# Issue throttling and completion semaphores of the indirect row dispatch and gather DMAs in a routed-expert kernel

A Trainium2 kernel in raw Bass, reviewed for correctness before it was run.

## The reference

~~~python
import numpy as np
import jax
import jax.numpy as jnp
def _softmax(x, axis=-1):
    return jax.nn.softmax(x, axis=axis)
def _gelu(x):
    return jax.nn.gelu(x, approximate=True)
def _silu(x):
    return jax.nn.silu(x)
def _sigmoid(x):
    return jax.nn.sigmoid(x)
def _layernorm(x, axis=-1, eps=1e-05):
    m = jnp.mean(x, axis=axis, keepdims=True)
    v = jnp.var(x, axis=axis, keepdims=True)
    return (x - m) / jnp.sqrt(v + eps)
def _scatter_add(tgt, idx, src, axis=0):
    return tgt.at[idx].add(src)
def _segment_sum(src, seg, n):
    return jax.ops.segment_sum(src, seg, n)
kernel_name = 'mk_recurrent_d1_jaxref_r8_b58ba0'
def setup_inputs(seed: int=0):
    np.random.seed(seed)
    _w = jnp.asarray
    def _L0_attn_setup():
        import jax, jax.numpy as jnp
        import numpy as np
        EMBED_DIM = 256
        NUM_HEADS = 32
        HEAD_DIM = EMBED_DIM // NUM_HEADS
        BATCH = 2
        SEQ_LEN = 256
        key = jax.random.key(seed)
        ks = jax.random.split(key, 5)
        scale = 1.0 / np.sqrt(EMBED_DIM)
        x = jax.random.normal(ks[0], (BATCH, SEQ_LEN, EMBED_DIM), dtype=jnp.float32)
        Wq = jax.random.normal(ks[1], (EMBED_DIM, EMBED_DIM), dtype=jnp.float32) * scale
        Wk = jax.random.normal(ks[2], (EMBED_DIM, EMBED_DIM), dtype=jnp.float32) * scale
        Wv = jax.random.normal(ks[3], (EMBED_DIM, EMBED_DIM), dtype=jnp.float32) * scale
        Wo = jax.random.normal(ks[4], (EMBED_DIM, EMBED_DIM), dtype=jnp.float32) * scale
        return {'x': x, 'Wq': Wq, 'Wk': Wk, 'Wv': Wv, 'Wo': Wo}
    _L0_attn_in = _L0_attn_setup()
    def _L0_ffn_setup():
        import jax, jax.numpy as jnp
        import numpy as np
        N_GROUP = 8
        TOPK_GROUP = 3
        TOP_K = 6
        ROUTED_SCALE = 1.0
        key = jax.random.key(seed)
        ks = jax.random.split(key, 8)
        B, S, H, I, E = (2, 256, 256, 128, 32)
        SI = 2 * I
        s = 0.02
        return {'hidden_states': jax.random.normal(ks[0], (B, S, H), jnp.float32), 'gate_weight': jax.random.normal(ks[1], (E, H), jnp.float32) * s, 'w1': jax.random.normal(ks[2], (E, I, H), jnp.float32) * s, 'w2': jax.random.normal(ks[3], (E, H, I), jnp.float32) * s, 'w3': jax.random.normal(ks[4], (E, I, H), jnp.float32) * s, 'sw1': jax.random.normal(ks[5], (SI, H), jnp.float32) * s, 'sw2': jax.random.normal(ks[6], (H, SI), jnp.float32) * s, 'sw3': jax.random.normal(ks[7], (SI, H), jnp.float32) * s}
    _L0_ffn_in = _L0_ffn_setup()
    _d = {'L0_attn_x': _L0_attn_in['x'], 'L0_attn_Wq': _L0_attn_in['Wq'], 'L0_attn_Wk': _L0_attn_in['Wk'], 'L0_attn_Wv': _L0_attn_in['Wv'], 'L0_attn_Wo': _L0_attn_in['Wo'], 'L0_ffn_gate_weight': _L0_ffn_in['gate_weight'], 'L0_ffn_w1': _L0_ffn_in['w1'], 'L0_ffn_w2': _L0_ffn_in['w2'], 'L0_ffn_w3': _L0_ffn_in['w3'], 'L0_ffn_sw1': _L0_ffn_in['sw1'], 'L0_ffn_sw2': _L0_ffn_in['sw2'], 'L0_ffn_sw3': _L0_ffn_in['sw3']}
    _x0 = _d['L0_attn_x']
    _d['L0_attn_x'] = jax.random.normal(jax.random.fold_in(jax.random.key(seed), 1), (8, 512, 256), dtype=_x0.dtype)
    del _x0
    return _d
def reference(L0_attn_x, L0_attn_Wq, L0_attn_Wk, L0_attn_Wv, L0_attn_Wo, L0_ffn_gate_weight, L0_ffn_w1, L0_ffn_w2, L0_ffn_w3, L0_ffn_sw1, L0_ffn_sw2, L0_ffn_sw3):
    def _L0_attn_ref(x, Wq, Wk, Wv, Wo):
        import jax, jax.numpy as jnp
        import numpy as np
        EMBED_DIM = 256
        NUM_HEADS = 32
        HEAD_DIM = EMBED_DIM // NUM_HEADS
        BATCH = 2
        SEQ_LEN = 256
        q = jnp.einsum('bse,ef->bsf', x, Wq)
        k = jnp.einsum('bse,ef->bsf', x, Wk)
        v = jnp.einsum('bse,ef->bsf', x, Wv)
        qT = jnp.swapaxes(q, 1, 2)
        kT = jnp.swapaxes(k, 1, 2)
        vT = jnp.swapaxes(v, 1, 2)
        attn_scores = jnp.einsum('bes,bfs->bef', qT, kT) / np.sqrt(HEAD_DIM)
        attn_weights = jax.nn.softmax(attn_scores, axis=-1)
        attn_output = jnp.einsum('bef,bfs->bes', attn_weights, vT)
        attn_output = jnp.swapaxes(attn_output, 1, 2)
        return jnp.einsum('bse,ef->bsf', attn_output, Wo)
    def _L0_ffn_ref(hidden_states, gate_weight, w1, w2, w3, sw1, sw2, sw3):
        import jax, jax.numpy as jnp
        import numpy as np
        N_GROUP = 8
        TOPK_GROUP = 3
        TOP_K = 6
        ROUTED_SCALE = 1.0
        B, S, H = hidden_states.shape
        x = hidden_states.reshape(-1, H)
        T = x.shape[0]
        E = gate_weight.shape[0]
        logits = x.astype(jnp.float32) @ gate_weight.astype(jnp.float32).T
        scores = jax.nn.softmax(logits, axis=-1)
        per_group = E // N_GROUP
        group_scores = scores.reshape(T, N_GROUP, per_group).max(axis=-1)
        _, group_idx = jax.lax.top_k(group_scores, TOPK_GROUP)
        group_mask = jax.nn.one_hot(group_idx, N_GROUP, dtype=scores.dtype).sum(axis=1)
        score_mask = jnp.repeat(group_mask, per_group, axis=1)
        tmp_scores = jnp.where(score_mask > 0, scores, 0.0)
        topk_weight, topk_idx = jax.lax.top_k(tmp_scores, TOP_K)
        topk_weight = topk_weight / (topk_weight.sum(axis=-1, keepdims=True) + 1e-20)
        topk_weight = topk_weight * ROUTED_SCALE
        combine = jnp.zeros((T, E), scores.dtype).at[jnp.arange(T)[:, None], topk_idx].add(topk_weight)
        def body(acc, ws):
            ew1, ew2, ew3, ce = ws
            h = jax.nn.silu(x @ ew1.T) * (x @ ew3.T)
            return (acc + ce[:, None] * (h @ ew2.T), None)
        y, _ = jax.lax.scan(body, jnp.zeros_like(x), (w1, w2, w3, combine.T))
        shared = jax.nn.silu(x @ sw1.T) * (x @ sw3.T) @ sw2.T
        return (y + shared).reshape(B, S, H)
    x = L0_attn_x
    xn = _layernorm(x, axis=-1)
    s = _L0_attn_ref(xn, L0_attn_Wq, L0_attn_Wk, L0_attn_Wv, L0_attn_Wo)
    g = _silu(_L0_ffn_ref(xn, L0_ffn_gate_weight, L0_ffn_w1, L0_ffn_w2, L0_ffn_w3, L0_ffn_sw1, L0_ffn_sw2, L0_ffn_sw3))
    x = x + s * g
    return x
_drawn_inputs = setup_inputs
def setup_inputs(seed=0):
    import zlib
    import numpy as np
    out = dict(_drawn_inputs(seed))
    spreads = {}
    factors = {'L0_attn_Wq': 7.196,
     'L0_attn_Wk': 7.267,
     'L0_attn_Wv': 7.167,
     'L0_attn_Wo': 7.189,
     'L0_ffn_gate_weight': 8.0,
     'L0_ffn_w1': 8.0,
     'L0_ffn_w2': 8.0,
     'L0_ffn_w3': 8.0,
     'L0_ffn_sw1': 7.606,
     'L0_ffn_sw2': 7.551,
     'L0_ffn_sw3': 7.53}
    for name, (base, spread) in spreads.items():
        noise = np.random.default_rng([zlib.crc32(name.encode()), seed]).standard_normal(out[name].shape)
        drawn = base * np.exp(spread * noise) if base else spread * noise
        out[name] = jnp.asarray(drawn.astype(out[name].dtype))
    for name, factor in factors.items():
        out[name] = (out[name] * factor).astype(out[name].dtype)
    return out
~~~

## The kernel before

This version passed the check below.

Parts that the change does not touch are left out, as marked.

~~~python
from contextlib import ExitStack
import numpy as np
import concourse.bass as bass
from concourse import mybir
ALU = mybir.AluOpType
ACT = mybir.ActivationFunctionType
F32 = mybir.dt.float32
BF16 = mybir.dt.bfloat16
F16 = mybir.dt.float16
I32 = mybir.dt.int32
AX_X = mybir.AxisListType.X
P = 128
B, S, H = 8, 512, 256
T = B * S
TILES = T // P
TB = S // P
HC = H // P
E, I, SI = 32, 128, 256
GROUPS, TOP_GROUPS, TOP_K = 8, 3, 6
PER_GROUP = E // GROUPS
HEAD_DIM = 8
SCALE = 1.0 / float(np.sqrt(HEAD_DIM))
EPS = 1e-5
XN_RING = 3
FLIGHT = 3
BATCH_ROWS = TB * TOP_K
WEXP = HC * 2 * I + H
EB = E // B
HALF = EB // 2
X_UP, W_UP = 256.0, 64.0
PARTS = ((0, 0), (0, 1), (1, 0))
SLOT_TILES = T * TOP_K // P + E
PAIRS, DEEP = SLOT_TILES // 2, 6
RING = 2 * DEEP
HELD = 12
GATHERS = TILES * TOP_K
GATHER_PAIRS = GATHERS // 2
BEHIND = 4 * DEEP
SLOTS = SLOT_TILES * P
def registers(nc, engine, table, at, n, most):
    return nc.values_load_multi_w_load_instructions(
        table[0:1, bass.ds(at, n)], engines=[engine], min_val=0, max_val=most,
        skip_runtime_bounds_check_because="the tables' entries are bounded where they are computed")[1]
def in_steps(*stages):
    for s in range(min(-lead for _, lead, _ in stages), max(n - lead for _, lead, n in stages)):
        for stage, lead, n in stages:
            if 0 <= s + lead < n:
                stage(s + lead)
def gated_attention_moe(nc, x, wq, wk_, wvT, wo, gwT, wexp, sw13T, sw2T, out):
    with ExitStack() as ctx:
        def sb(name, shape, dt=F32):
            return ctx.enter_context(nc.sbuf_tensor(name, shape, dt))
        def sem(name):
            return ctx.enter_context(nc.semaphore(name))
        def sems(name, n):
            return [sem(f"{name}{i}") for i in range(n)]
        slots_d = nc.dram_tensor("slots_d", [SLOTS, H], F32).ap()
        ysh_d = nc.dram_tensor("ysh_d", [T, H], F32).ap()
        table_d = nc.dram_tensor("table_d", [2 * P], I32).ap()
        x_b, ysh_b = (a.rearrange("(b t p) c -> b p t c", t=TB, p=P) for a in (x, ysh_d))
        x_t, ysh_t, out_t = (a.rearrange("(t p) c -> t p c", p=P) for a in (x, ysh_d, out))
        w_all = sb("w_all", [P, E * WEXP])
        s_all = sb("s_all", [P, TILES * H])
        places = {"at": 0}
        early = sb("early", [P, 9632])
        def carve(n, dt=F32):
            places["at"] += n
            v = early[:, places["at"] - n:places["at"]]
            return v if dt == F32 else v.bitcast(dt)
        def chunks(v, c=HC):
            return v.rearrange("p (c n) -> p c n", c=c)
        xn = [chunks(carve(TB * H), TB) for _ in range(XN_RING)]
        xnT = [chunks(carve(HC * S)) for _ in range(2)]
        w_q, w_k, w_vT, w_o, sw2 = (chunks(carve(HC * H)) for _ in range(5))
        raw_at = (2 * TB * H, 2 * HC * S + XN_RING * TB * H + 5 * HC * H)
        raw_last = [early[:, at:at + HALF * WEXP].rearrange("p (e c) -> p e c", e=HALF) for at in raw_at]
        sw13_raw = w_all[:, (E - 2) * WEXP:(E - 2) * WEXP + 2 * HC * SI]
        sw13 = sb("sw13", [P, 2, 2, HC, SI], F16)
        xnT16 = sb("xnT16", [P, 2, HC, S], F16)
        g_w = sb("g_w", [P, HC, E])
        pad = sb("pad", [P, H])
        ident = sb("ident", [P, P])
        tri = sb("tri", [P, P], BF16)
        ones = sb("ones", [P, P], BF16)
        work = sb("work", [P, 9 * 512 + 1024])
        def part(at, n, c=None):
            return chunks(work[:, at:at + n], c) if c else work[:, at:at + n]
        g_s, a_s, p_s, r_s, m_s = (part(512 * k, 512, HC) for k in range(5))
        silu_s = [part(2560 + 512 * k, 512) for k in range(2)]
        hT_s = part(3584, 1024, HC)
        y_s = part(4608, 1024, TB)
        mx, nmx, rsum, rinv = (sb(n, [P, HC]) for n in ("mx", "nmx", "rsum", "rinv"))
        slot = part(0, RING * H, RING)
        at = RING * H
        xT = [part(at + 2 * H * k, 2 * H).bitcast(F16).rearrange("p (s h c n) -> p s h c n", s=2, h=2, c=HC)
              for k in range(2)]
# ... lines 97 to 101 left out
        assert at <= work.shape[1]
        gath = early[:, 0:RING * H].rearrange("p (k c) -> p k c", k=RING)
        at = raw_at[0] + HALF * WEXP
        w_off = early[0:1, at:at + SLOT_TILES].bitcast(I32)
        assert RING * H <= at and at + SLOT_TILES <= XN_RING * TB * H + HC * S
        at = XN_RING * TB * H + HC * S
        y_e = early[:, at:at + RING * H].rearrange("p (k c) -> p k c", k=DEEP)
        at += RING * H
        x_l, ysh_l, g_l, o_l = ([early[:, at + (2 * n + k) * H:at + (2 * n + k + 1) * H] for k in range(2)] for n in range(4))
        assert at + 8 * H <= places["at"] + HALF * WEXP
# ... lines 112 to 116 left out
        cnt_et, inc_et, pos, wts = gt, eq, pref, scores
        by_rank = carve(BATCH_ROWS * E)
        sel16 = sb("sel16", [P, full], BF16)
        restart = sb("restart", [P, full])
        restart4 = sb("restart4", [P, full])
        restart8 = sb("restart8", [P, gfull])
        top8 = sb("top8", [P, TB, 8])
        row1, row2, row3 = (sb(n, [P, TB]) for n in ("row1", "row2", "row3"))
        slot_at = sb("slot_at", [P, GATHERS], I32)
        wk = sb("wk", [P, GATHERS])
        first = sb("first", [P, E])
        grown, moved = (sb(n, [P, E, 1 + TB]) for n in ("grown", "moved"))
        stay = early[:, places["at"] - BATCH_ROWS * E - 5 * gfull:places["at"] - BATCH_ROWS * E].rearrange(
            "p (e t) -> p e t", e=E)
        steps = sb("steps", [P, 1 + full])
        grown_i = by_rank[:, 0:full].bitcast(I32)
        step_et, fresh, apart = (by_rank[:, k * full:(k + 1) * full] for k in range(1, 4))
        ends = by_rank[:, 4 * full:5 * full + 1]
        start_et = apart
        at = places["at"] - BATCH_ROWS * E - 5 * gfull - 7 * full
        older = early[:, at:at + E * (1 + TB)]
        pairs = early[:, at + 3 * full:at + 5 * full]
        gain = sb("gain", [P, 2])
        tile_i = sb("tile_i", [P, 2], I32)
        tile_row = sb("tile_row", [P, 2])
        expert, expert_i = sb("expert", [P, 2]), sb("expert_i", [P, 2], I32)
        table = sb("table", [P, 2], I32)
        stats = sb("stats", [P, TB, 6])
        mv = sb("mv", [P, TB, 2])
        var, std, rough, newt, rstd = (sb(n, [P, TB]) for n in ("var", "std", "rough", "newt", "rstd"))
        ps = ctx.enter_context(nc.psum_tensor("ps", [P, 8, 512], F32))
        s_const = sem("s_const")
        s_w = sem("s_w")
        s_gw = sem("s_gw")
        s_wexp = sem("s_wexp")
        s_wlast = sem("s_wlast")
        s_whi = sem("s_whi")
        s_wlo = sem("s_wlo")
        s_x = sems("s_x", B)
        s_stats = sem("s_stats")
        s_ln = sem("s_ln")
        s_var = sem("s_var")
        s_warm = sem("s_warm")
        s_std = sem("s_std")
        s_xn = sem("s_xn")
        s_xt_ps = sem("s_xt_ps")
        s_xt = sem("s_xt")
        s_xthi = sem("s_xthi")
        s_xtlo = sem("s_xtlo")
        s_sw_raw = sem("s_sw_raw")
        s_swhi, s_swlo = sem("s_swhi"), sem("s_swlo")
        s_lg_ps = sem("s_lg_ps")
        s_lg = sem("s_lg")
        s_chain = sem("s_chain")
        s_shift = sem("s_shift")
        s_exp = sem("s_exp")
        s_sel = sem("s_sel")
        s_cnt = sem("s_cnt")
        s_pos = sem("s_pos")
        s_slots = sem("s_slots")
        s_wk = sem("s_wk")
        s_table = sem("s_table")
        s_table_d = sem("s_table_d")
        s_tables = sem("s_tables")
        s_pads = sems("s_pads", B)
        s_disp = sems("s_disp", FLIGHT)
        s_g_ps, s_a_ps, s_s_ps, s_r_ps, s_m_ps = (sem(f"s_{n}_ps") for n in "gasrm")
        s_g, s_a, s_p, s_r, s_m = (sem(f"s_{n}") for n in "gaprm")
        s_ab_ps = sem("s_ab_ps")
        s_silu = sem("s_silu")
        s_h = sem("s_h")
        s_y_ps = sem("s_y_ps")
        s_y = sem("s_y")
        s_at_ps = sem("s_at_ps")
        s_at = sem("s_at")
        s_mx = sem("s_mx")
        s_nmx = sem("s_nmx")
        s_ex = sem("s_ex")
        s_ri = sem("s_ri")
        s_ysh = sems("s_ysh", 2)
        s_slot = sems("s_slot", DEEP)
        s_eT_ps, s_eab_ps, s_ehT_ps, s_ey_ps = (sem(n) for n in ("s_eT_ps", "s_eab_ps", "s_ehT_ps", "s_ey_ps"))
        s_eThi, s_eT, s_esilu, s_eh = (sem(n) for n in ("s_eThi", "s_eT", "s_esilu", "s_eh"))
        s_ehThi, s_ehT, s_ey = (sem(n) for n in ("s_ehThi", "s_ehT", "s_ey"))
        s_store = sems("s_store", DEEP)
        s_gath = sems("s_gath", RING)
        s_xl, s_yshl, s_out = (sems(n, 2) for n in ("s_xl", "s_yshl", "s_out"))
        s_acc, s_gate, s_sg, s_o = (sem(n) for n in ("s_acc", "s_gate", "s_sg", "s_o"))
        def turned_half(v, n):
            return v[:, :, 2 * n * P:(2 * n + 2) * P]
        def turned_psum(n):
            return chunks(ps[:, 2 + n, :])
        def count_bank(b):
            return 2 if b == 0 else 5
        def weights_of(b, low):
            return w16[:, b * (EB * 2 * WEXP):(b + 1) * (EB * 2 * WEXP)].rearrange(
                "p (e c) -> p e c", e=EB)[:, :, low * WEXP:(low + 1) * WEXP]
        def raw_weights(b):
            return w_all[:, (b + 1) * (EB * WEXP):(b + 2) * (EB * WEXP)].rearrange("p (e c) -> p e c", e=EB)
        def up(p):
            return ps[:, 2 + p % 2, :].rearrange("p (h w n) -> p h w n", h=2, w=2)
        def rows_of(b):
            return s_all[:, b * TB * H:(b + 1) * TB * H]
        block = ctx.enter_context(nc.Block())
        ENG = mybir.EngineType
        @block.sync
        def _(sp):
            def load_x(b):
                sp.dma_start(rows_of(b).rearrange("p (t c) -> p t c", c=H), x_b[b]).then_inc(s_x[b], 16)
            for b in range(2):
                load_x(b)
            for dst, src in ((w_k, wk_), (w_q, wq), (sw2, sw2T), (w_o, wo), (w_vT, wvT)):
                sp.dma_start(dst, src.rearrange("(c p) n -> p c n", p=P)).then_inc(s_w, 16)
            sp.wait_ge(s_const, 2)
            at = 0
            for b in range(B):
                to = (b + 1) * BATCH_ROWS + E
                if b >= 2:
                    sp.wait_ge(s_sel, b - 1)
                    load_x(b)
                sp.dma_start(slots_d[at * P:to * P].rearrange("(n p) c -> p n c", p=P),
                             pad[:].unsqueeze(1).to_broadcast([P, to - at, H])).then_inc(s_pads[b], 16)
                at = to
            sp.wait_ge(s_table, 1)
            for f in range(FLIGHT):
                sp.wait_ge(s_disp[f], 16 * (BATCH_ROWS // FLIGHT) * (B - 2))
            sp.wait_ge(s_at, 2 * (B - 1))
            for k in range(2):
                at = ((B - 1) * EB + k * HALF) * WEXP
                sp.dma_start(raw_last[k], wexp[:, at:at + HALF * WEXP].rearrange("p (e c) -> p e c", e=HALF)).then_inc(
                    s_wlast, 16)
            with nc.allow_non_contiguous_dma(reason="a small table"):
                sp.dma_start(table_d.rearrange("(c p) -> p c", p=P), table[:]).then_inc(s_table_d, 16)
            sp.wait_ge(s_table_d, 16)
            sp.dma_start(w_off, table_d[0:SLOT_TILES].unsqueeze(0)).then_inc(s_tables, 16)
            sp.wait_ge(s_tables, 16)
            for f in range(FLIGHT):
                sp.wait_ge(s_disp[f], 16 * (BATCH_ROWS // FLIGHT) * B)
            sp.wait_ge(s_at, 2 * B)
            for k in range(2):
                sp.wait_ge(s_ysh[k], 16 * (B // 2))
            sp.wait_ge(s_wlo, B + 1)
            def rows_of_pair(p):
                return slots_d[p * (2 * P):(p + 1) * (2 * P), :].rearrange("(h p) c -> p h c", p=P)
            def load_slots(p):
                k = p % DEEP
                if p >= DEEP:
                    sp.wait_ge(s_eT_ps, p - DEEP + 1)
                sp.dma_start(slot[:, 2 * k:2 * k + 2, :], rows_of_pair(p)).then_inc(s_slot[k], 16)
            def store_y(p):
                sp.wait_ge(s_ey, p + 1)
                sp.dma_start(rows_of_pair(p), y_e[:, p % DEEP, :].rearrange("p (h c) -> p h c", h=2)).then_inc(
                    s_store[p % DEEP], 16)
            def load_shared(q):
                if q % 3 == 2:
                    t = q // 3
                    if t >= 2:
                        sp.wait_ge(s_acc, t * TOP_K - 2 * TOP_K + 1)
                    sp.dma_start(ysh_l[t % 2], ysh_t[t]).then_inc(s_yshl[t % 2], 16)
            def load_x_again(q):
                if q % 3 == 0:
                    t = q // 3
                    if t >= 2:
                        sp.wait_ge(s_o, t - 1)
                    sp.dma_start(x_l[t % 2], x_t[t]).then_inc(s_xl[t % 2], 16)
            def store_out(q):
                if q % 3 == 0:
                    t = q // 3
                    sp.wait_ge(s_o, t + 1)
                    sp.dma_start(out_t[t], o_l[t % 2]).then_inc(s_out[t % 2], 16)
            in_steps((store_y, -2, PAIRS), (load_slots, DEEP, PAIRS), (load_shared, -BEHIND + DEEP, GATHER_PAIRS),
                     (load_x_again, -BEHIND, GATHER_PAIRS), (store_out, -BEHIND - DEEP, GATHER_PAIRS))
            for k in range(2):
                sp.wait_ge(s_out[k], 16 * (TILES // 2))
        @block.gpsimd
        def _(pool):
            pool.memset(ident[:], 0.0).then_inc(s_const, 1)
            pool.memset(pad[:], 0.0).then_inc(s_const, 1)
            pool.memset(tri[:], 1.0).then_inc(s_const, 1)
            pool.memset(ones[:], 1.0).then_inc(s_const, 1)
            for r in (restart, restart4, restart8):
                pool.memset(r[:], 1.0).then_inc(s_const, 1)
            pool.iota(tile_i[:], pattern=[[P * P, 2]], base=0, channel_multiplier=P).then_inc(s_const, 1)
            pool.wait_ge(s_const, 8)
            pool.affine_select(out=ident[:], in_=ident[:], compare_op=ALU.not_equal, fill=1.0,
                               base=0, pattern=[[-1, P]], channel_multiplier=1).then_inc(s_const, 1)
            pool.affine_select(out=tri[:], in_=tri[:], compare_op=ALU.is_gt, fill=0.0,
                               base=0, pattern=[[1, P]], channel_multiplier=-1).then_inc(s_const, 1)
            for r, n in ((restart, E), (restart4, TB), (restart8, GROUPS)):
                pool.memset(r[:].rearrange("p (t e) -> p t e", e=n)[:, :, 0:1], 0.0).then_inc(s_const, 1)
            for b in range(B):
                pool.wait_ge(s_xn, b * TB + TB)
                pool.wait_ge(s_slots, b + 1)
                pool.wait_ge(s_pads[b], 16)
                for t in range(TB):
                    for k in range(TOP_K):
                        at = b * BATCH_ROWS + t * TOP_K + k
                        if at >= FLIGHT:
                            pool.wait_ge(s_disp[at % FLIGHT], 16 * (at // FLIGHT))
                        pool.indirect_dma_start(slots_d[:, :], bass.IndirectOffsetOnAxis(ap=slot_at[:, at:at + 1], axis=0),
                                                xn[b % XN_RING][:, t, :], None, bounds_check=SLOTS - 1,
                                                oob_is_err=False).then_inc(s_disp[at % FLIGHT], 16)
            stored = 0
            for t in range(TILES):
                complete = min(-(-((t + 1) * TOP_K + E - 1) // 2), PAIRS)
                for pair in range(stored, complete):
                    pool.wait_ge(s_store[pair % DEEP], 16 * (pair // DEEP + 1))
                stored = complete
                for k in range(TOP_K):
                    at = t * TOP_K + k
                    if at >= RING:
                        pool.wait_ge(s_acc, at - RING + 1)
                    if at >= FLIGHT:
                        pool.wait_ge(s_gath[(at - FLIGHT) % RING], 16 * ((at - FLIGHT) // RING) + 16)
                    pool.indirect_dma_start(gath[:, at % RING, :], None, slots_d[:, :],
                                            bass.IndirectOffsetOnAxis(ap=slot_at[:, at:at + 1], axis=0),
                                            bounds_check=SLOTS - 1, oob_is_err=False).then_inc(s_gath[at % RING], 16)
        @block.scalar
        def _(act):
            act.dma_start(g_w[:], gwT.rearrange("(c p) n -> p c n", p=P)).then_inc(s_gw, 16)
            act.dma_start(sw13_raw.rearrange("p (w c n) -> p w c n", w=2, c=HC),
                          sw13T.rearrange("w (c p) n -> p w c n", p=P)).then_inc(s_sw_raw, 16)
            def root(b):
                act.wait_ge(s_var, b + 1)
                act.activation(std[:], var[:], ACT.Sqrt).then_inc(s_std, 1)
            def turned(b):
                for n in range(2):
                    act.wait_ge(s_xt_ps, b * 2 + n + 1)
                    act.activation(turned_half(xnT[b % 2], n), turned_psum(n), ACT.Copy).then_inc(s_xt, 1)
            def gate_scores(b):
                act.wait_ge(s_lg_ps, b + 1)
                if b >= 1:
                    act.wait_ge(s_shift, b)
                act.activation(logits, ps[:, 4, 0:full], ACT.Copy).then_inc(s_lg, 1)
                for n in range(2):
                    act.activation(turned_half(xnT16[:, 0], n), turned_psum(n), ACT.Copy, scale=X_UP).then_inc(s_xthi, 1)
                act.wait_ge(s_shift, b + 1)
                act.activation(expd, shifted, ACT.Exp).then_inc(s_exp, 1)
            def high_weights(b):
                act.wait_ge(s_wexp, b * 16 + 16)
                if b >= 1:
                    act.wait_ge(s_wlo, b)
                act.activation(weights_of(b, 0), raw_weights(b), ACT.Copy, scale=W_UP).then_inc(s_whi, 1)
            def high_weights_last():
                act.wait_ge(s_wlast, 32)
                act.wait_ge(s_wlo, B - 1)
                for k in range(2):
                    act.activation(weights_of(B - 1, 0)[:, k * HALF:(k + 1) * HALF], raw_last[k], ACT.Copy,
                                   scale=W_UP).then_inc(s_whi, 1)
            def gram(b):
                act.wait_ge(s_g_ps, b * HC + HC)
                act.activation(g_s, chunks(ps[:, 0, :]), ACT.Copy).then_inc(s_g, 1)
            def batch(b):
                last = b == B - 1
                if not last:
                    act.dma_start(w_all[:, (b + 1) * (EB * WEXP):(b + 2) * (EB * WEXP)],
                                  wexp[:, b * (EB * WEXP):(b + 1) * (EB * WEXP)]).then_inc(s_wexp, 16)
                act.wait_ge(s_a_ps, b + 1)
                act.activation(a_s, chunks(ps[:, 1, :]), ACT.Copy).then_inc(s_a, 1)
                for m in range(HC):
                    act.wait_ge(s_ab_ps, b * HC + m + 1)
                    act.activation(silu_s[m], ps[:, 4 + 2 * m, :], ACT.Silu, scale=1.0 / (X_UP * W_UP)).then_inc(s_silu, 1)
                if not last:
                    turned(b + 1)
                act.wait_ge(s_nmx, b + 1)
                for c in range(HC):
                    act.activation(p_s[:, c, :], ps[:, 0, c * H:(c + 1) * H], ACT.Exp, bias=nmx[:, c:c + 1],
                                   scale=SCALE, accum_out=rsum[:, c:c + 1]).then_inc(s_ex, 1)
                if last:
                    high_weights_last()
                else:
                    gate_scores(b + 1)
                for n in range(2):
                    if n == 0 and b >= 1:
                        act.wait_ge(s_ysh[(b - 1) % 2], 16 * ((b - 1) // 2) + 16)
                    act.wait_ge(s_y_ps, b * 2 + n + 1)
                    act.activation(y_s[:, 2 * n:2 * n + 2, :],
                                   ps[:, 6 + n, :].rearrange("p (t c) -> p t c", c=H), ACT.Copy).then_inc(s_y, 1)
                    if n == 0:
# ... lines 396 to 455 left out
        def _(pe):
            pe.wait_ge(s_const, 13)
            pe.wait_ge(s_gw, 16)
            def turn(b):
                for n in range(2):
# ... lines 461 to 465 left out
                    for t in range(2):
                        for c in range(HC):
                            mm = pe.transpose(ps[:, 2 + n, (c * 2 + t) * P:(c * 2 + t + 1) * P],
                                              xn[b % XN_RING][:, 2 * n + t, c * P:(c + 1) * P], ident[:])
                    mm.then_inc(s_xt_ps, 1)
            def gate(b):
# ... lines 472 to 504 left out
            def gram(b, m):
                for t in range(TB):
                    mm = pe.matmul(ps[:, 0, m * H:(m + 1) * H], xn[b % XN_RING][:, t, m * P:(m + 1) * P],
                                   xn[b % XN_RING][:, t, :], start=(t == 0), stop=(t == TB - 1))
                mm.then_inc(s_g_ps, 1)
            def batch(b):
# ... lines 511 to 566 left out
            def turn_rows(p):
                if p >= 1:
                    pe.wait_ge(s_eT, p)
                pe.wait_ge(s_slot[p % DEEP], p // DEEP * 16 + 16)
                for h in range(2):
                    for c in range(HC):
                        mm = pe.transpose(ps[:, 0, (h * HC + c) * P:(h * HC + c + 1) * P],
                                          slot[:, 2 * (p % DEEP) + h, c * P:(c + 1) * P], ident[:])
                mm.then_inc(s_eT_ps, 1)
            def hidden(p):
                hold(p)
                pe.wait_ge(s_eT, p + 1)
                if p >= 2:
                    pe.wait_ge(s_eh, p - 1)
                for h in range(2):
                    for n, (x_low, w_low) in enumerate(PARTS):
                        for k in range(HC):
                            mm = pe.matmul(ps[:, 2 + p % 2, h * 2 * I:(h + 1) * 2 * I], xT[p % 2][:, x_low, h, k, :],
                                           w16[:, bass.ds(at_weights[2 * p + h] + w_low * WEXP + k * 2 * I, 2 * I)],
                                           start=(n == 0 and k == 0), stop=(n == 2 and k == HC - 1))
                mm.then_inc(s_eab_ps, 1)
            def turn_hidden(p):
                pe.wait_ge(s_eh, p + 1)
                if p >= 2:
                    pe.wait_ge(s_ehT, p - 1)
                for h in range(2):
                    mm = pe.transpose(ps[:, 4 + p % 2, h * P:(h + 1) * P], h_e[p % 2][:, h, :], ident[:])
                mm.then_inc(s_ehT_ps, 1)
            def expert_out(p):
                pe.wait_ge(s_ehT, p + 1)
                if p >= 2:
                    pe.wait_ge(s_ey, p - 1)
                for h in range(2):
                    for n, (h_low, w_low) in enumerate(PARTS):
                        mm = pe.matmul(ps[:, 6 + p % 2, h * H:(h + 1) * H], hT_e[p % 2][:, h_low, h, :],
                                       w16[:, bass.ds(at_weights[2 * p + h] + w_low * WEXP + HC * 2 * I, H)],
                                       start=(n == 0), stop=(n == 2))
                mm.then_inc(s_ey_ps, 1)
            in_steps((turn_hidden, 0, PAIRS), (expert_out, -1, PAIRS), (turn_rows, 3, PAIRS), (hidden, 2, PAIRS))
        @block.vector
        def _(dve):
            LN_STEPS = 8
            def normal(b):
                base = b * LN_STEPS
                dve.wait_ge(s_x[b], 16)
                for t in range(TB):
                    dve.bn_stats(stats[:, t, :], rows_of(b)[:, t * H:(t + 1) * H]).then_inc(s_stats, 1)
                dve.wait_ge(s_stats, b * TB + TB)
                for t in range(TB):
                    ins = dve.bn_aggr(mv[:, t, :], stats[:, t, :])
                ins.then_inc(s_ln, 1)
                dve.wait_ge(s_ln, base + 1)
                dve.tensor_scalar(var[:], mv[:, :, 1], EPS, None, ALU.add).then_inc(s_var, 1)
                dve.wait_ge(s_std, b + 1)
                dve.reciprocal(rough[:], std[:]).then_inc(s_ln, 1)
                dve.wait_ge(s_ln, base + 2)
                dve.tensor_tensor(newt[:], rough[:], rough[:], ALU.mult).then_inc(s_ln, 1)
                dve.wait_ge(s_ln, base + 3)
                dve.tensor_tensor(newt[:], newt[:], var[:], ALU.mult).then_inc(s_ln, 1)
                dve.wait_ge(s_ln, base + 4)
                dve.tensor_scalar(newt[:], newt[:], -0.5, 1.5, ALU.mult, ALU.add).then_inc(s_ln, 1)
                dve.wait_ge(s_ln, base + 5)
                dve.tensor_tensor(rstd[:], rough[:], newt[:], ALU.mult).then_inc(s_ln, 3)
                dve.wait_ge(s_ln, base + LN_STEPS)
                if b >= XN_RING:
                    for f in range(FLIGHT):
                        dve.wait_ge(s_disp[f], 16 * (BATCH_ROWS // FLIGHT) * (b - XN_RING + 1))
                    dve.wait_ge(s_g_ps, (b - XN_RING + 1) * HC)
                for t in range(TB):
                    dve.tensor_scalar(xn[b % XN_RING][:, t, :], rows_of(b)[:, t * H:(t + 1) * H],
                                      mv[:, t, 0:1], rstd[:, t:t + 1], ALU.subtract, ALU.mult).then_inc(s_xn, 1)
            links = {"n": 0}
            def then(ins):
                links["n"] += 1
                ins.then_inc(s_chain, 1)
                dve.wait_ge(s_chain, links["n"])
            def by(v, n):
                return v.rearrange("p (t e) -> p t e", e=n)
            def spread(v, n):
                return v.unsqueeze(2).to_broadcast([P, v.shape[1], n])
            def every_tile(v):
                return v.unsqueeze(1).to_broadcast([P, TB, E])
            def choose(vals, n, k, above, same, prefix, chosen, again):
                for t in range(TB):
                    ins = dve.max(top8[:, t, :], vals[:, t * n:(t + 1) * n])
                then(ins)
                kth = top8[:, :, k - 1:k].to_broadcast([P, TB, n])
                dve.tensor_tensor(by(above, n), by(vals, n), kth, ALU.is_gt)
                then(dve.tensor_tensor(by(same, n), by(vals, n), kth, ALU.is_equal))
                dve.tensor_reduce(row1[:], by(above, n), AX_X, ALU.add)
                then(dve.tensor_tensor_scan(prefix, again, same, 0.0, ALU.mult, ALU.add))
                then(dve.tensor_tensor(by(prefix, n), by(prefix, n), spread(row1[:], n), ALU.add))
                then(dve.scalar_tensor_tensor(prefix, prefix, float(k), same, ALU.is_le, ALU.mult))
                then(dve.tensor_tensor(chosen, above, prefix, ALU.add))
            def route(b):
                dve.wait_ge(s_lg, b + 1)
                then(dve.tensor_reduce(row1[:], by(logits, E), AX_X, ALU.max))
                dve.tensor_tensor(by(shifted, E), by(logits, E), spread(row1[:], E), ALU.subtract).then_inc(s_shift, 1)
                for n in range(2):
                    dve.wait_ge(s_xthi, b * 2 + n + 1)
                    dve.scalar_tensor_tensor(turned_half(xnT16[:, 1], n), turned_psum(n), X_UP, turned_half(xnT16[:, 0], n),
                                             ALU.mult, ALU.subtract).then_inc(s_xtlo, 1)
                dve.wait_ge(s_exp, b + 1)
                then(dve.tensor_reduce(row2[:], by(expd, E), AX_X, ALU.add))
                then(dve.reciprocal(row3[:], row2[:]))
                then(dve.tensor_tensor(by(scores, E), by(expd, E), spread(row3[:], E), ALU.mult))
                then(dve.tensor_reduce(gs, scores.rearrange("p (n g) -> p n g", g=PER_GROUP), AX_X, ALU.max))
                choose(gs, GROUPS, TOP_GROUPS, ggt, geq, gpref, gsel, restart8[:])
                then(dve.tensor_tensor(masked.rearrange("p (n g) -> p n g", g=PER_GROUP),
                                       scores.rearrange("p (n g) -> p n g", g=PER_GROUP),
                                       gsel.unsqueeze(2).to_broadcast([P, gfull, PER_GROUP]), ALU.mult))
                choose(masked, E, TOP_K, gt, eq, pref, sel, restart[:])
                dve.tensor_copy(sel16[:], sel).then_inc(s_sel, 1)
            def place(b):
                def by_expert(v):
                    return v.rearrange("p (e t) -> p e t", t=TB)
                def by_tile(v):
                    return v.rearrange("p (e t) -> p t e", t=TB)
                dve.memset(stay[:, :, 0:1], 0.0)
                dve.wait_ge(s_cnt, b + 1)
                then(dve.tensor_copy(by_tile(cnt_et), by(ps[:, count_bank(b), 0:full], E)))
                then(dve.tensor_tensor_scan(inc_et, restart4[:], cnt_et, 0.0, ALU.mult, ALU.add))
                then(dve.tensor_tensor(by_expert(inc_et), by_expert(inc_et), spread(first[:], TB), ALU.add))
                dve.tensor_tensor(start_et, inc_et, cnt_et, ALU.subtract)
                dve.tensor_copy(first[:], by_expert(inc_et)[:, :, TB - 1])
                then(dve.tensor_scalar(grown_i, inc_et, float(P - 1), None, ALU.add))
                dve.tensor_tensor(by(pos, E), by(ps[:, count_bank(b), full:2 * full], E), by_tile(start_et),
                                  ALU.add).then_inc(s_pos, 1)
                then(dve.tensor_scalar(grown_i, grown_i, -P, None, ALU.bitwise_and))
                then(dve.tensor_copy(grown[:, :, 1:], by_expert(grown_i)))
                then(dve.tensor_tensor(by_expert(step_et), grown[:, :, 1:], grown[:, :, 0:TB], ALU.subtract))
                dve.tensor_scalar(stay[:, :, 1:], by_expert(step_et), -1.0 / P, 1.0, ALU.mult, ALU.add)
# ... lines 699 to 719 left out
                then(ins)
                dve.tensor_scalar(slot_at[:, b * BATCH_ROWS:(b + 1) * BATCH_ROWS].rearrange("p (t k) -> p t k", k=TOP_K),
                                  top8[:, :, 0:TOP_K], -1.0, None, ALU.add).then_inc(s_slots, 1)
                for c in range(2):
# ... lines 724 to 728 left out
            def weigh(b):
                to = wk[:, b * BATCH_ROWS:(b + 1) * BATCH_ROWS]
                ranked = by_rank.rearrange("p (t k e) -> p t k e", t=TB, k=TOP_K)
                def every_rank(v):
# ... lines 733 to 801 left out
            def sums(q):
# ... lines 803 to 807 left out
                for at in (2 * q, 2 * q + 1):
                    if at >= 1:
                        dve.wait_ge(s_acc, at)
                    dve.wait_ge(s_gath[at % RING], 16 * (at // RING) + 16)
                    dve.scalar_tensor_tensor(ps[:, 1, 0:H], gath[:, at % RING, :], wk[:, at:at + 1],
                                             ysh_l[k] if at % TOP_K == 0 else ps[:, 1, 0:H], ALU.mult, ALU.add).then_inc(s_acc, 1)
                if q % 3 == 1 and t >= 1:
# ... lines 815 to 841 left out
def kernel(L0_attn_x, L0_attn_Wq, L0_attn_Wk, L0_attn_Wv, L0_attn_Wo, L0_ffn_gate_weight, L0_ffn_w1, L0_ffn_w2,
# ... lines 843 to 860 left out
    a["sw2T"] = lay(np.asarray(L0_ffn_sw2).T)
    nc = bacc.Bacc("TRN2", target_bir_lowering=False, num_devices=1)
    aps = [nc.dram_tensor(f"in_{n}", v.shape, mybir.dt.from_np(v.dtype), kind="ExternalInput").ap() for n, v in a.items()]
    out = nc.dram_tensor("out", (T, H), F32, kind="ExternalOutput").ap()
# ... lines 865 to 868 left out
~~~

## The change

The Pool engine used to keep at most three indirect DMAs in flight, both when scattering normalised rows into `slots_d` and when gathering expert outputs back. The change removes that throttle so that Pool can issue a whole batch of scatters without stalling, and so that gathers are limited only by the `RING` of buffers. Dispatch completions are now spread over twelve semaphores, two scatters of a batch on each. The consumers in the sync and vector programs wait for per-batch totals on all twelve.

~~~diff
--- before.py
+++ after.py
@@ -21,9 +21,9 @@
 HEAD_DIM = 8
 SCALE = 1.0 / float(np.sqrt(HEAD_DIM))
 EPS = 1e-5
 XN_RING = 3
-FLIGHT = 3
+DISPS = 12
 BATCH_ROWS = TB * TOP_K
 WEXP = HC * 2 * I + H
 EB = E // B
 HALF = EB // 2
@@ -178,9 +178,9 @@
         s_table = sem("s_table")
         s_table_d = sem("s_table_d")
         s_tables = sem("s_tables")
         s_pads = sems("s_pads", B)
-        s_disp = sems("s_disp", FLIGHT)
+        s_disp = sems("s_disp", DISPS)
         s_g_ps, s_a_ps, s_s_ps, s_r_ps, s_m_ps = (sem(f"s_{n}_ps") for n in "gasrm")
         s_g, s_a, s_p, s_r, s_m = (sem(f"s_{n}") for n in "gaprm")
         s_ab_ps = sem("s_ab_ps")
         s_silu = sem("s_silu")
@@ -237,10 +237,10 @@
                 sp.dma_start(slots_d[at * P:to * P].rearrange("(n p) c -> p n c", p=P),
                              pad[:].unsqueeze(1).to_broadcast([P, to - at, H])).then_inc(s_pads[b], 16)
                 at = to
             sp.wait_ge(s_table, 1)
-            for f in range(FLIGHT):
-                sp.wait_ge(s_disp[f], 16 * (BATCH_ROWS // FLIGHT) * (B - 2))
+            for f in range(DISPS):
+                sp.wait_ge(s_disp[f], 16 * (BATCH_ROWS // DISPS) * (B - 2))
             sp.wait_ge(s_at, 2 * (B - 1))
             for k in range(2):
                 at = ((B - 1) * EB + k * HALF) * WEXP
                 sp.dma_start(raw_last[k], wexp[:, at:at + HALF * WEXP].rearrange("p (e c) -> p e c", e=HALF)).then_inc(
@@ -249,10 +249,10 @@
                 sp.dma_start(table_d.rearrange("(c p) -> p c", p=P), table[:]).then_inc(s_table_d, 16)
             sp.wait_ge(s_table_d, 16)
             sp.dma_start(w_off, table_d[0:SLOT_TILES].unsqueeze(0)).then_inc(s_tables, 16)
             sp.wait_ge(s_tables, 16)
-            for f in range(FLIGHT):
-                sp.wait_ge(s_disp[f], 16 * (BATCH_ROWS // FLIGHT) * B)
+            for f in range(DISPS):
+                sp.wait_ge(s_disp[f], 16 * (BATCH_ROWS // DISPS) * B)
             sp.wait_ge(s_at, 2 * B)
             for k in range(2):
                 sp.wait_ge(s_ysh[k], 16 * (B // 2))
             sp.wait_ge(s_wlo, B + 1)
@@ -310,13 +310,11 @@
                 pool.wait_ge(s_pads[b], 16)
                 for t in range(TB):
                     for k in range(TOP_K):
                         at = b * BATCH_ROWS + t * TOP_K + k
-                        if at >= FLIGHT:
-                            pool.wait_ge(s_disp[at % FLIGHT], 16 * (at // FLIGHT))
                         pool.indirect_dma_start(slots_d[:, :], bass.IndirectOffsetOnAxis(ap=slot_at[:, at:at + 1], axis=0),
                                                 xn[b % XN_RING][:, t, :], None, bounds_check=SLOTS - 1,
-                                                oob_is_err=False).then_inc(s_disp[at % FLIGHT], 16)
+                                                oob_is_err=False).then_inc(s_disp[at % DISPS], 16)
             stored = 0
             for t in range(TILES):
                 complete = min(-(-((t + 1) * TOP_K + E - 1) // 2), PAIRS)
                 for pair in range(stored, complete):
@@ -325,10 +323,8 @@
                 for k in range(TOP_K):
                     at = t * TOP_K + k
                     if at >= RING:
                         pool.wait_ge(s_acc, at - RING + 1)
-                    if at >= FLIGHT:
-                        pool.wait_ge(s_gath[(at - FLIGHT) % RING], 16 * ((at - FLIGHT) // RING) + 16)
                     pool.indirect_dma_start(gath[:, at % RING, :], None, slots_d[:, :],
                                             bass.IndirectOffsetOnAxis(ap=slot_at[:, at:at + 1], axis=0),
                                             bounds_check=SLOTS - 1, oob_is_err=False).then_inc(s_gath[at % RING], 16)
         @block.scalar
@@ -628,10 +624,10 @@
                 dve.wait_ge(s_ln, base + 5)
                 dve.tensor_tensor(rstd[:], rough[:], newt[:], ALU.mult).then_inc(s_ln, 3)
                 dve.wait_ge(s_ln, base + LN_STEPS)
                 if b >= XN_RING:
-                    for f in range(FLIGHT):
-                        dve.wait_ge(s_disp[f], 16 * (BATCH_ROWS // FLIGHT) * (b - XN_RING + 1))
+                    for f in range(DISPS):
+                        dve.wait_ge(s_disp[f], 16 * (BATCH_ROWS // DISPS) * (b - XN_RING + 1))
                     dve.wait_ge(s_g_ps, (b - XN_RING + 1) * HC)
                 for t in range(TB):
                     dve.tensor_scalar(xn[b % XN_RING][:, t, :], rows_of(b)[:, t * H:(t + 1) * H],
                                       mv[:, t, 0:1], rstd[:, t:t + 1], ALU.subtract, ALU.mult).then_inc(s_xn, 1)
~~~

## The check

The check is the build for the chip, then a run in the instruction-level simulator with its race detector on. The run must end, and the outputs must be finite and agree with the reference within bounds. The ways it can end:

A. it passes
B. a data race: two accesses to the same memory (SBUF, PSUM or DRAM) that nothing orders, a PSUM bank conflict among them
C. a semaphore race: a wait that different increments can meet, or an increment or clear that is not ordered with a wait and can change what the wait sees
D. deadlock or hang: instructions wait on each other for ever, whether the build finds the cycle, the simulator stops, or the run times out
E. NaN or inf turns up in an output or on the way
F. wrong values: finite, but they differ from the reference by more than the check allows
G. a read of memory that was never written or still holds another tile's data, or an access out of bounds
H. the build refuses the kernel: no space, an operand or instruction that the hardware rules do not allow, or a check of the builder such as low-precision accumulation
I. the chip stops the program with an error

## The review, before the run

**Counting.** `BATCH_ROWS` is 24, so `BATCH_ROWS // DISPS` is 2 with no remainder, and a batch starts at a multiple of 12. Each `s_disp[f]` therefore gains exactly 32 per batch and 256 in all. The final wait `16 * (BATCH_ROWS // DISPS) * B` is 256, every increment there is, so it can be met in only one way. No total is unreachable, so there is no deadlock. Nine more semaphores fit.

**Gathers.** The throttle on `s_gath[(at - FLIGHT) % RING]` is gone, but `pool.wait_ge(s_acc, at - RING + 1)` remains. The vector engine raises `s_acc` for entry `at - 12` only after waiting on `s_gath` for that same entry. Each `s_gath` semaphore thus has one DMA in flight, and its `gath` slot has been read before reuse. `gath` overlays the `xn` ring. The first gather waits for `s_store`, which follows the sync program's full 256 wait. This part is safe.

**Scatter destinations.** Slots are distinct and padding is awaited with `s_pads[b]`. Several scatters already overlapped before, and because the slots are distinct, more of them add no new write conflict.

**Dispatch semaphores.** This deserves the least trust. The removed line `pool.wait_ge(s_disp[at % FLIGHT], 16 * (at // FLIGHT))` did two jobs. It limited the flight, and it ordered each increment of a semaphore after the previous DMA on that semaphore. An intermediate threshold therefore identified particular DMAs.

Now Pool's only waits before batch b are `s_xn`, `s_slots` and `s_pads[b]`. None of them says that batch b-1 has finished reading. The only link back is that `s_xn` for batch b follows `normal(b)`, which waits for batches up to b-3.

Take the sync wait `16 * (BATCH_ROWS // DISPS) * (B - 2)`, which is 192 and is meant to say that batches 0 to 5 are done. `s_disp[0]` carries at = 120 and 132 of batch 5, 144 and 156 of batch 6, and 168 and 180 of batch 7.

The last `normal` is `normal(7)`, which waits for 32 * 5 = 160, that is batches 0 to 4. Nothing makes batch 6 wait for batch 5. If DMA 132 has posted 15 of its 16 increments and DMA 144 has posted one, the count is 192 and the wait passes. `s_table` gives no protection, since it comes with the last placement, when batches 6 and 7 may already be issued.

The Trainium skill's DMA page states that completion is not FIFO per issuing engine. It also says that two in-flight DMAs sharing a semaphore can satisfy a threshold before the earlier one has landed. One Pool queue therefore does not repair this.

The guarded memory is real. `raw_last[0]` starts at `2 * TB * H`, the first column of `xn[2]`, which batch 5 uses because 5 % 3 = 2. An early pass lets the weight load overwrite rows that scatter 132 is still reading.

The wait in `normal(b)`, 32 * (b - 2), has the same form. It is ambiguous if `place(b-2)` precedes it in the vector program. That order lies in omitted lines, but the sync wait is enough on its own.

**How it would show.** Simulated timing may well complete DMAs in order, so values may come out right. A race detector that checks which increments can meet a wait should object to the sync wait at 192, or earlier to `normal`. It could instead be reported as a data race on `xn`. It passes only if the detector assumes that DMAs of one queue complete in order. The existing per-batch `s_x` and `s_pads` semaphores suggest it does not.

**Numerics, shapes, layouts.** These are unchanged, with no new operands.

Chances: A 14%, B 9%, C 72%, D 1%, E 0.5%, F 1.5%, G 1%, H 0.5%, I 0.5%.

Forecast: C

## The result

The version failed with a semaphore race.

~~~text
SemaphoreRace: DVE (I-17092) waits for semaphore $149 s_disp0 >= 32, which can be met by Pool (I-771) (incremented it to 16), Pool (I-807) (incremented it to 32) and also by Pool (I-921) (incremented it to 80), Pool (I-957) (incremented it to 96): on hardware the wait may pass after either.
~~~

## The repair

A later version passed the same check. Against the failing version:

~~~diff
--- before.py
+++ after.py
@@ -16,19 +16,19 @@
 TB = S // P
 HC = H // P
 E, I, SI = 32, 128, 256
 GROUPS, TOP_GROUPS, TOP_K = 8, 3, 6
 PER_GROUP = E // GROUPS
 HEAD_DIM = 8
 SCALE = 1.0 / float(np.sqrt(HEAD_DIM))
 EPS = 1e-5
 XN_RING = 3
-DISPS = 12
+COUNTS = 12
 BATCH_ROWS = TB * TOP_K
 WEXP = HC * 2 * I + H
 EB = E // B
 HALF = EB // 2
 X_UP, W_UP = 256.0, 64.0
 PARTS = ((0, 0), (0, 1), (1, 0))
 SLOT_TILES = T * TOP_K // P + E
 PAIRS, DEEP = SLOT_TILES // 2, 6
 RING = 2 * DEEP
@@ -173,19 +173,19 @@
         s_sel = sem("s_sel")
         s_cnt = sem("s_cnt")
         s_pos = sem("s_pos")
         s_slots = sem("s_slots")
         s_wk = sem("s_wk")
         s_table = sem("s_table")
         s_table_d = sem("s_table_d")
         s_tables = sem("s_tables")
         s_pads = sems("s_pads", B)
-        s_disp = sems("s_disp", DISPS)
+        s_disp = [sems(f"s_disp{r}_", COUNTS) for r in range(XN_RING)]
         s_g_ps, s_a_ps, s_s_ps, s_r_ps, s_m_ps = (sem(f"s_{n}_ps") for n in "gasrm")
         s_g, s_a, s_p, s_r, s_m = (sem(f"s_{n}") for n in "gaprm")
         s_ab_ps = sem("s_ab_ps")
         s_silu = sem("s_silu")
         s_h = sem("s_h")
         s_y_ps = sem("s_y_ps")
         s_y = sem("s_y")
         s_at_ps = sem("s_at_ps")
         s_at = sem("s_at")
@@ -232,32 +232,33 @@
             for b in range(B):
                 to = (b + 1) * BATCH_ROWS + E
                 if b >= 2:
                     sp.wait_ge(s_sel, b - 1)
                     load_x(b)
                 sp.dma_start(slots_d[at * P:to * P].rearrange("(n p) c -> p n c", p=P),
                              pad[:].unsqueeze(1).to_broadcast([P, to - at, H])).then_inc(s_pads[b], 16)
                 at = to
             sp.wait_ge(s_table, 1)
-            for f in range(DISPS):
-                sp.wait_ge(s_disp[f], 16 * (BATCH_ROWS // DISPS) * (B - 2))
+            for landed in s_disp[2]:
+                sp.wait_ge(landed, 16 * (BATCH_ROWS // COUNTS) * 2)
             sp.wait_ge(s_at, 2 * (B - 1))
             for k in range(2):
                 at = ((B - 1) * EB + k * HALF) * WEXP
                 sp.dma_start(raw_last[k], wexp[:, at:at + HALF * WEXP].rearrange("p (e c) -> p e c", e=HALF)).then_inc(
                     s_wlast, 16)
             with nc.allow_non_contiguous_dma(reason="a small table"):
                 sp.dma_start(table_d.rearrange("(c p) -> p c", p=P), table[:]).then_inc(s_table_d, 16)
             sp.wait_ge(s_table_d, 16)
             sp.dma_start(w_off, table_d[0:SLOT_TILES].unsqueeze(0)).then_inc(s_tables, 16)
             sp.wait_ge(s_tables, 16)
-            for f in range(DISPS):
-                sp.wait_ge(s_disp[f], 16 * (BATCH_ROWS // DISPS) * B)
+            for k, n in enumerate((3, 3, 2)):
+                for landed in s_disp[k]:
+                    sp.wait_ge(landed, 16 * (BATCH_ROWS // COUNTS) * n)
             sp.wait_ge(s_at, 2 * B)
             for k in range(2):
                 sp.wait_ge(s_ysh[k], 16 * (B // 2))
             sp.wait_ge(s_wlo, B + 1)
             def rows_of_pair(p):
                 return slots_d[p * (2 * P):(p + 1) * (2 * P), :].rearrange("(h p) c -> p h c", p=P)
             def load_slots(p):
                 k = p % DEEP
                 if p >= DEEP:
@@ -307,19 +308,19 @@
             for b in range(B):
                 pool.wait_ge(s_xn, b * TB + TB)
                 pool.wait_ge(s_slots, b + 1)
                 pool.wait_ge(s_pads[b], 16)
                 for t in range(TB):
                     for k in range(TOP_K):
                         at = b * BATCH_ROWS + t * TOP_K + k
                         pool.indirect_dma_start(slots_d[:, :], bass.IndirectOffsetOnAxis(ap=slot_at[:, at:at + 1], axis=0),
                                                 xn[b % XN_RING][:, t, :], None, bounds_check=SLOTS - 1,
-                                                oob_is_err=False).then_inc(s_disp[at % DISPS], 16)
+                                                oob_is_err=False).then_inc(s_disp[b % XN_RING][at % COUNTS], 16)
             stored = 0
             for t in range(TILES):
                 complete = min(-(-((t + 1) * TOP_K + E - 1) // 2), PAIRS)
                 for pair in range(stored, complete):
                     pool.wait_ge(s_store[pair % DEEP], 16 * (pair // DEEP + 1))
                 stored = complete
                 for k in range(TOP_K):
                     at = t * TOP_K + k
                     if at >= RING:
@@ -619,20 +620,20 @@
                 dve.tensor_tensor(newt[:], rough[:], rough[:], ALU.mult).then_inc(s_ln, 1)
                 dve.wait_ge(s_ln, base + 3)
                 dve.tensor_tensor(newt[:], newt[:], var[:], ALU.mult).then_inc(s_ln, 1)
                 dve.wait_ge(s_ln, base + 4)
                 dve.tensor_scalar(newt[:], newt[:], -0.5, 1.5, ALU.mult, ALU.add).then_inc(s_ln, 1)
                 dve.wait_ge(s_ln, base + 5)
                 dve.tensor_tensor(rstd[:], rough[:], newt[:], ALU.mult).then_inc(s_ln, 3)
                 dve.wait_ge(s_ln, base + LN_STEPS)
                 if b >= XN_RING:
-                    for f in range(DISPS):
-                        dve.wait_ge(s_disp[f], 16 * (BATCH_ROWS // DISPS) * (b - XN_RING + 1))
+                    for landed in s_disp[b % XN_RING]:
+                        dve.wait_ge(landed, 16 * (BATCH_ROWS // COUNTS) * (b // XN_RING))
                     dve.wait_ge(s_g_ps, (b - XN_RING + 1) * HC)
                 for t in range(TB):
                     dve.tensor_scalar(xn[b % XN_RING][:, t, :], rows_of(b)[:, t * H:(t + 1) * H],
                                       mv[:, t, 0:1], rstd[:, t:t + 1], ALU.subtract, ALU.mult).then_inc(s_xn, 1)
             links = {"n": 0}
             def then(ins):
                 links["n"] += 1
                 ins.then_inc(s_chain, 1)
                 dve.wait_ge(s_chain, links["n"])
~~~

## Why

**The lines.** After the change every scatter increments `s_disp[at % DISPS]` by 16, and Pool no longer waits for the previous scatter on that semaphore before it issues the next. The deleted line `pool.wait_ge(s_disp[at % FLIGHT], 16 * (at // FLIGHT))` had done that. With it, increment n+1 of a semaphore could not begin before increment n was complete, so an intermediate total always stood for one set of DMAs.

**The wait in the message.** `normal(b)` waits for `16 * (BATCH_ROWS // DISPS) * (b - XN_RING + 1)`, which is 32 * (b - 2). On `s_disp[0]` the value 32 belongs to `normal(3)`. It is meant to say that batch 0 has finished reading `xn[0]`, which `normal(3)` then overwrites.

In issue order `s_disp[0]` receives entries at = 0, 12, 24, 36, 48 and 60, with totals 16, 32, 48, 64, 80 and 96. The intended pair, incrementing to 16 and 32, is at = 0 and 12, in batch 0. The other pair, to 80 and 96, is at = 48 and 60, in batch 2, since 48 // 24 = 2.

**Why nothing orders them.** Before batch 2 Pool waits only for `s_xn`, `s_slots` and `s_pads[b]`. `normal(2)` skips the dispatch wait because 2 is less than `XN_RING`, so `s_xn` for batch 2 does not depend on the completion of a batch 0 scatter, and `s_pads[2]` follows no dispatch wait either. Where `place(2)`, which raises `s_slots`, stands in the vector program is not printed. Had `s_slots` for batch 2 come after the wait of `normal(3)` in the vector program, the message could not name batch 2. So batch 2 could be issued before that wait.

An example: scatter 0 has posted all 16 increments, scatter 12 has posted 13, and one engine that ran ahead has posted one each for scatters 24, 36 and 48. The sum is 32 and the wait passes, while scatter 12 may still be reading `xn[0][:, 2, :]`.

**What repairs it.**
- `s_disp = [sems(f"s_disp{r}_", COUNTS) for r in range(XN_RING)]` and `.then_inc(s_disp[b % XN_RING][at % COUNTS], 16)` give each `xn` buffer its own set of semaphores.
- `normal(3)` now waits for 32 on `s_disp[0]`, which carries only batches 0, 3 and 6. Batch 3 cannot be issued before `s_xn` from `normal(3)`, and that comes after the wait. Only batch 0 can supply the 32. In the same way 64 at `normal(6)` means batches 0 and 3.
- The sync wait on `s_disp[2]` is for 64, which is all that batches 2 and 5 ever post. It guards `raw_last[0]`, which starts at `xn[2]`. The old total of 192 on shared semaphores had the same weakness as the reported wait.
- The last wait uses counts 3, 3 and 2, which are the full totals of the three sets.

This is a cure, because each wait now names one set of DMAs. Two scatters of one batch still share a semaphore, which is harmless since the wait asks for both.

**What has nothing to do with it.** The rename to `COUNTS` changes nothing. The gather throttle stays removed in the version that passed, so that removal was not the fault. The scatter throttle stays removed too: the check accepted the number of scatters in flight once the totals were no longer shared between buffers.

**Not settled.** The message does not list batch 1, with totals 48 and 64, and nothing shown says why. The check stopped at the wait in `normal`, so whether the sync wait at 192 would have been reported is not run.

## On a chip

It can do harm on a chip: `normal(3)` could overwrite `xn[0]` while a batch 0 scatter still reads it, and rows of batch 3 would land in slots of batch 0 with no error. The Trainium skill's page on DMA supports this: the sixteen engines post their increments independently, and early increments of a later DMA on a shared semaphore can fill the count, which it reports as observed on trn2. How often this kernel's timing would hit it is not run.

## The review in hindsight

The review forecast C and was right. The deciding step was to see that the removed wait "did two jobs", and that without it "Nothing makes batch 6 wait for batch 5". It listed Pool's remaining waits and found none that says batch b-1 has finished reading; the only link back reached batch b-3.

It worked its numbers on the sync wait at 192 and gave the wait in `normal` second place, as having "the same form". The tool reported `normal` first, at 32 on `s_disp0`. The review tied that case to omitted lines: "It is ambiguous if `place(b-2)` precedes it in the vector program." That reserve was fair, because the order of `normal` and `place` is not printed. The message names increments of batch 2 against the wait of `normal(3)`, so the overlap reached batch b-1.

Its statement that the gathers were safe without their throttle is consistent with the repair, which leaves that throttle out and passed.

## What to carry to other kernels

When a throttle on DMA issue is removed, look for the waits elsewhere that counted on it: the throttle may have been what made an intermediate semaphore total mean particular DMAs. For each threshold below the final total, list every increment that can arrive before the wait passes. If a later DMA can contribute, the count does not prove that the earlier one has finished. With one set of semaphores per reused buffer, check that the next round on that buffer can be issued only after the wait, and that the wait asks for everything posted on the set up to then.
